# A change to a kernel

A Trainium2 kernel in raw Bass. Each change is traced through the code before it is run; then its result is given, and at the end why.

## The inputs

From the reference program:

~~~python
kernel_name = 'mk_early_fusion_d1_tok_img1024_r4_4831ce'
~~~

The reference program's inputs, by name, type and shape:

~~~text
x: float32 [16, 3, 96, 96]
txt: float32 [16, 32, 256]
L0_tok_cls_token: float32 [1, 1, 256]
L0_tok_cls_pos_embedding: float32 [1, 1, 256]
L0_tok_ln1_g: float32 [768]
L0_tok_ln1_b: float32 [768]
L0_tok_W: float32 [768, 256]
L0_tok_bias: float32 [256]
L0_tok_ln2_g: float32 [256]
L0_tok_ln2_b: float32 [256]
L0_attn_wq: float32 [256, 256]
L0_attn_wk: float32 [256, 256]
L0_attn_wv: float32 [256, 256]
L0_ffn_shared_up: float32 [1, 256, 1024]
L0_ffn_shared_down: float32 [1, 1024, 256]
L0_ffn_routed_up: float32 [8, 256, 1024]
L0_ffn_routed_down: float32 [8, 1024, 256]
L0_ffn_router_w: float32 [256, 8]
~~~

## The kernel

This version passes the check below. Parts that the changes do not touch are left out, as marked.

~~~python
from contextlib import ExitStack
import concourse.bass as bass
from concourse import mybir
F32 = mybir.dt.float32
F32R = mybir.dt.float32r
I32 = mybir.dt.int32
U32 = mybir.dt.uint32
ALU = mybir.AluOpType
ACT = mybir.ActivationFunctionType
AX = mybir.AxisListType
P = 128
NB, NPATCH, NTXT, D, F, NE = 16, 36, 32, 256, 1024, 8
SEQ = 1 + NPATCH + NTXT
T = NB * SEQ
PATCH = 768
EPS = 1e-5
KD = D // P
KF = F // P
TOK = 96
NTOK = NB * NPATCH // TOK
KP = PATCH // P
GB = 4
NG = NB // GB
GT = GB * SEQ
QSCALE = 1.0 / 16.0
NT = -(-T // P)
TPAD = NT * P
ROWS = [min(P, T - P * i) for i in range(NT)]
NBUF_FLAT = 3
LAG = 3
SG = 3
NSG = NT // SG
SN = SG * P
TILES = (2 * T - NE) // P + NE
XW = D + 5
C_TOK, C_EXP, C_GATE = D, D + 1, D + 3
CAP = -(-T // P)
RING = 3
EW = 2 * KD * F
UPW = KD * F
NX = NE + 1
S_VALID, S_RANK, S_THR, S_TILE = 0, NT, NT + NE, NT + NE + CAP
S_TOK = S_TILE + TILES
S_ONE = S_TOK + NT + 1
NSMALL = S_ONE + NE
def fusion_layer(nc, patches, txt, cls_token, cls_pos, ln1_gb, tok_w, tok_bias, ln2_g, ln2_b,
# ... lines 47 to 50 left out
    def sb(name, shape, dt=F32, where=ctx, side="left"):
        return where.enter_context(nc.sbuf_tensor(name, shape, dt, side=side))
    def sem(name):
        return ctx.enter_context(nc.semaphore(name))
    img_d = nc.dram_tensor("img_tokens", [NB * NPATCH, D], F32).ap()
    h2_d = nc.dram_tensor("h_after_attention", [T, D], F32).ap()
    slots_d = nc.dram_tensor("slots", [TILES * P, XW], F32).ap()
    with ctx:
# ... lines 59 to 91 left out
        ring0 = early.enter_context(nc.sbuf_tensor("ring0", [P, 2 * EW], F32))
# ... lines 93 to 98 left out
        wvs = ring0[:, n:n + KD * D].rearrange("p (k d) -> p k d", k=KD)
        xp = sb("xp", [TOK, NTOK, PATCH], where=early)
        lngb = sb("lngb", [P, 2, KP], where=early)
        xT = sb("xT", [P, 2, KP, TOK], where=early)
        tt = sb("tt", [TOK, 3, D], where=early)
        vecs = sb("vecs", [TOK, 3, D], where=early)
        tst = sb("tst", [TOK, 2 * NTOK, 12], where=early)
        tmv = sb("tmv", [TOK, 2 * NTOK, 2], where=early)
        trs = sb("trs", [TOK, 2 * NTOK], where=early)
        clsr = sb("clsr", [1, 3, D], where=early)
        wqk2 = sb("wqk2", [P, 2, 2, KD, D], F32R, where=early)
        wv2 = sb("wv2", [P, 2, KD, D], F32R, where=early)
        rope = sb("rope", [P, 2, SEQ], where=early)
        h = sb("h", [SEQ, NB, D], where=early)
        hn = sb("hn", [SEQ, GB, D], where=early)
# ... lines 114 to 117 left out
        hT = sb("hT", [P, 2, 2, KD, GT], F32R, where=early)
        qks = sb("qks", [P, 2, 2, GT], where=early)
        qsin = sb("qsin", [P, 2, 2, GT], where=early)
        qk = sb("qk", [P, 2, 2, GT], where=early)
        sc = sb("sc", [SEQ, GB, SEQ], where=early)
# ... lines 123 to 137 left out
        ps = ctx.enter_context(nc.psum_tensor("ps", [P, 8, 512], F32))
        patches_in = [sem(f"patches_in{i}") for i in range(NTOK)]
        tok_w_in, tok_vec_in, consts_in = sem("tok_w_in"), sem("tok_vec_in"), sem("consts_in")
        attn_w_in, cls_in, router_in = sem("attn_w_in"), sem("cls_in"), sem("router_in")
        s_dve = sem("dve_chain")
        s_pool = sem("pool_chain")
# ... lines 144 to 146 left out
        t_mm, t_stats2, t_rstd2, t_done = sem("t_mm"), sem("t_stats2"), sem("t_rstd2"), sem("t_done")
        cls_ready, first_in = sem("cls_ready"), sem("first_in")
        pe_in, rope_in, text_in = sem("pe_in"), sem("rope_in"), sem("text_in")
        img_out = [sem(f"img_out{i}") for i in range(NTOK)]
        h_in = [sem(f"h_in{i}") for i in range(NG)]
        a_stats, a_rstd, a_normed, a_tr, a_hT = (sem(n) for n in ("a_stats", "a_rstd", "a_normed", "a_tr", "a_hT"))
        a_norm_in, a_low, a_w = sem("a_norm_in"), sem("a_low"), sem("a_w")
        a_qks, a_sin = sem("a_qks"), sem("a_sin")
        a_qk, a_rope, a_v, a_vs = (sem(n) for n in ("a_qk", "a_rope", "a_v", "a_vs"))
        a_scores, a_sub, a_exp, a_pT, a_pTs = (sem(n) for n in ("a_scores", "a_sub", "a_exp", "a_pT", "a_pTs"))
# ... lines 157 to 179 left out
        def flat_tiles_after(g):
            return [i for i in range(NT) if needs[i] == g]
        flat_bank = [2 + i % 2 if needs[i] < NG - 1 else 4 + 2 * (i % 2) for i in range(NT)]
        hidden_bank, turned_bank = 2, 0
        up_bank, down_bank = (2, 3), (0, 1, 5)
        block = ctx.enter_context(nc.Block())
        def run_steps(eng, step):
            for s in range(-1, 3):
                step(s, s % 2, first=True, x=s >= 0, tr=s >= 0)
            pairs = (TILES - 2 - 3) // 2
            with eng.Fori(0, pairs) as i:
                for c in range(2):
                    step(2 * i + (3 + c), (3 + c) % 2)
            for s in range(3 + 2 * pairs, TILES + 1):
                step(s, s % 2, x=s + 2 < TILES, up=s + 1 < TILES, tr=s < TILES)
        @block.sync
        def _(sp):
            for i in range(NTOK):
                sp.dma_start(xp[:, i, :], patches[TOK * i:TOK * (i + 1), :]).then_inc(patches_in[i], 16)
            for n, v in enumerate((tok_bias, ln2_g, ln2_b)):
                sp.dma_start(vecs[:, n, :], v.partition_broadcast(TOK)).then_inc(tok_vec_in, 16)
            sp.dma_start(clsr[:, 0, :], cls_token).then_inc(cls_in, 16)
            sp.dma_start(clsr[:, 1, :], cls_pos).then_inc(cls_in, 16)
            sp.dma_start(pe[:, :, :], c_pe).then_inc(pe_in, 16)
            sp.dma_start(h[1 + NPATCH:SEQ, :, :], txt.rearrange("b s d -> s b d")).then_inc(text_in, 16)
            for n, w in enumerate((wq, wk)):
                sp.dma_start(wqk[:, n, :, :], w.rearrange("(k p) d -> p k d", p=P)).then_inc(attn_w_in, 16)
            sp.dma_start(wvs[:, :, :], wv.rearrange("(k p) d -> p k d", p=P)).then_inc(attn_w_in, 16)
            sp.dma_start(rope[:, :, :], c_rope).then_inc(rope_in, 16)
            sp.dma_start(small[:, :], c_small).then_inc(consts_in, 16)
            sp.dma_start(rw[:, :, :], router_w.rearrange("(k p) e -> p k e", p=P)).then_inc(router_in, 16)
            sp.wait_ge(cls_ready, 1)
            sp.dma_start(h[0:1, :, :], clsr[0:1, 2:3, :].to_broadcast([1, NB, D])).then_inc(text_in, 16)
            g = 0
            for i in range(NTOK):
                sp.wait_ge(t_done, i + 1)
                sp.dma_start(img_d[TOK * i:TOK * (i + 1), :], tt[:, i % 3, :]).then_inc(img_out[i], 16)
                while g < NG and NPATCH * GB * (g + 1) <= TOK * (i + 1):
                    for j in range(i + 1):
                        sp.wait_ge(img_out[j], 16)
                    sp.dma_start(h[1:1 + NPATCH, GB * g:GB * (g + 1), :],
                                 img_d[NPATCH * GB * g:NPATCH * GB * (g + 1), :].rearrange("(b s) d -> s b d", s=NPATCH)
                                 ).then_inc(h_in[g], 16)
                    g += 1
            sp.wait_ge(empty_row, 1)
            sp.dma_start(slots_d.rearrange("(t p) w -> p t w", p=P),
                         gact[:, 0:1, 0:XW].to_broadcast([P, TILES, XW])).then_inc(slots_init, 16)
            sp.dma_start(out[T:T + P, :], gact[:, 0, 0:D]).then_inc(slots_init, 16)
            for g in range(NG):
                sp.wait_ge(a_h2, g + 1)
                sp.dma_start(h2_d[GT * g:GT * (g + 1), :].rearrange("(b s) d -> s b d", s=SEQ),
                             h[:, GB * g:GB * (g + 1), :]).then_inc(h2_out[g], 16)
                sp.wait_ge(h2_out[g], 16)
                for i in flat_tiles_after(g + 1):
                    if i >= NBUF_FLAT:
                        sp.wait_ge(f_base, i - NBUF_FLAT + 1)
                        sp.wait_ge(f_normed, i - NBUF_FLAT + 1)
                    n = i % NBUF_FLAT
                    sp.dma_start(h2f[0:ROWS[i], n, :], h2_d[P * i:P * i + ROWS[i], :]).then_inc(f_in[n], 16)
            for q in range(NSG - 1):
                sp.wait_ge(s_base, SG * (q + 1))
                sp.dma_start(out[SN * q:SN * (q + 1), :].rearrange("(i p) d -> p i d", p=P),
                             base[:, SG * q:SG * (q + 1), :]).then_inc(base_out, 16)
            sp.wait_ge(slots_out, 16 * 2 * NT)
            for t in range(2):
                sp.dma_start(xg[:, t, :], slots_d[P * t:P * (t + 1), :]).then_inc(x_in[t], 16)
            with sp.Fori(0, (TILES - 3) // 2) as i:
                for c in range(2):
                    sp.wait_ge(x_tr, 2 * i + (1 + c))
                    sp.wait_ge(x_meta, 2 * i + (1 + c))
                    sp.dma_start(xg[:, c, :], slots_d[bass.ds(2 * P * i + P * (2 + c), P), :]).then_inc(x_in[c], 16)
            t = TILES - 1
            sp.wait_ge(x_tr, t - 1)
            sp.wait_ge(x_meta, t - 1)
            sp.dma_start(xg[:, t % 2, :], slots_d[P * t:P * (t + 1), :]).then_inc(x_in[t % 2], 16)
            sp.wait_ge(y_out, 16 * TILES)
        @block.gpsimd
        def _(pool):
            link_count = [0]
            def link(ins):
                link_count[0] += 1
                ins.then_inc(s_pool, 1)
                pool.wait_ge(s_pool, link_count[0])
            def load_weights(n):
                if n < 2 * NX:
                    if n >= 2:
                        pool.wait_ge(w_free, n - 1)
                    pool.dma_start(stage[:, n % 2, :], (w_up, w_dn)[n % 2][n // 2, :, :]).then_inc(w_in[n % 2], 16)
            def tiles_before(x):
                return pool.value_load(tend_int[0:1, x - 1:x], min_val=0, max_val=TILES)
            def split(x, part, c0, c1):
                pool.wait_ge(w_in[part], 16 * (x + 1))
                hi, lo = (ring[:, x % RING, v, UPW * part + c0:UPW * part + c1] for v in range(2))
                link(nc.gpsimd.tensor_scalar(hi, stage[:, part, c0:c1], 1.0, 0.0, ALU.mult, ALU.add))
                return nc.gpsimd.tensor_tensor(lo, stage[:, part, c0:c1], hi.bitcast(F32), ALU.subtract)
            def turn_done(x):
                pool.wait_ge(w_free, 2 * x + 2)
                pool.sem_inc(w_ready, 4)
            def prepare_half(x, part):
                if x > RING and part == 0:
                    pool.wait_ge(ffn_done, tiles_before(x - RING) + 1)
                    pool.sem_inc(slot_free, 1)
                elif x == RING and part == 0:
                    pool.wait_ge(ffn_done, 1)
                split(x, part, 0, UPW).then_inc(w_free, 1)
                if part == 1:
                    turn_done(x)
                load_weights(2 * x + part + 2)
            link(nc.gpsimd.memset(half_neg[:, :], -0.5))
            pool.sem_inc(half_ready, 1)
            nc.gpsimd.memset(hT_n[:, :, :, T:TPAD].bitcast(F32), 0.0).then_inc(pads, 1)
            def root(o, i, n, done):
                nc.gpsimd.tensor_tensor(o, i, half_neg[0:n, 0:o.shape[-1]], ALU.pow).then_inc(done, 1)
            def attention_root(g):
                pool.wait_ge(a_stats, g + 1)
                root(ars[:, g, :], amv[:, g, :, 1], SEQ, a_rstd)
            for k in range(NTOK + 4):
                if k < NTOK:
                    pool.wait_ge(t_stats, k + 1)
                    root(trs[:, k:k + 1], tmv[:, k, 1:2], TOK, t_rstd)
                if k == NTOK + 3:
                    attention_root(1)
                i = k - 4
                if 0 <= i < NTOK:
                    pool.wait_ge(t_norm2, i + 1)
                    o = tt[:, i % 3, :]
                    link(nc.gpsimd.tensor_tensor(o, o, vecs[:, 1, :], ALU.mult))
                    nc.gpsimd.tensor_tensor(o, o, pe[:, i, :], ALU.add).then_inc(t_done, 1)
                if k == NTOK + 1:
                    attention_root(0)
                i = k - 3
                if 0 <= i < NTOK:
                    pool.wait_ge(t_stats2, i + 1)
                    root(trs[:, NTOK + i:NTOK + i + 1], tmv[:, NTOK + i, 1:2], TOK, t_rstd2)
                if k == 3:
                    pool.wait_ge(tok_vec_in, 48)
                    pool.wait_ge(pe_in, 16)
                    link(nc.gpsimd.tensor_tensor(pe[:, :, :], pe[:, :, :],
                                                 vecs[:, 2:3, :].to_broadcast([TOK, NTOK, D]), ALU.add))
                    pool.wait_ge(cls_in, 32)
                    nc.gpsimd.tensor_tensor(clsr[:, 2, :], clsr[:, 0, :], clsr[:, 1, :], ALU.add).then_inc(cls_ready, 1)
                if k in (1, 2):
                    load_weights(k - 1)
            def attention_sin(g):
                if g == 0:
                    pool.wait_ge(rope_in, 16)
                if g >= 1:
                    pool.wait_ge(a_rope, g)
                for n in (1, 0):
                    pool.wait_ge(a_qks, 2 * g + 2 - n)
                    last = nc.gpsimd.tensor_tensor(
                        qsin[:, n, :, :].rearrange("p w (b s) -> p (w b) s", b=GB),
                        qks[:, n, :, :].rearrange("p w (b s) -> p (w b) s", b=GB),
                        rope[:, 1:2, :].to_broadcast([P, 2 * GB, SEQ]), ALU.mult)
                    last.then_inc(a_sin, 1)
            def flat_roots(g):
                for i in flat_tiles_after(g):
                    pool.wait_ge(f_stats, i + 1)
                    root(rs2[0:ROWS[i], i:i + 1], mv2[0:ROWS[i], i, 1:2], ROWS[i], f_rstd)
            def flat_bases(g):
                for i in flat_tiles_after(g):
                    pool.wait_ge(f_normed, i + 1)
                    r = ROWS[i]
                    nc.gpsimd.tensor_tensor(base[0:r, i, :], h2f[0:r, i % NBUF_FLAT, :], hx[0:r, i, 0:D],
                                            ALU.add).then_inc(f_base, 1)
            def shared_piece(n):
                part = n // 2
                last = split(0, part, UPW // 2 * (n % 2), UPW // 2 * (n % 2 + 1))
                if n % 2:
                    last.then_inc(w_free, 1)
                    if n == 3:
                        turn_done(0)
                    load_weights(part + 2)
            attention_root(2)
            attention_sin(0)
            pool.wait_ge(a_w, 1)
            pool.wait_ge(t_mm, NTOK)
            shared_piece(0)
            attention_root(3)
            for g in range(NG):
                if g + 1 < NG:
                    attention_sin(g + 1)
                if g < 3:
                    shared_piece(g + 1)
                flat_roots(g)
                flat_bases(g)
            pool.wait_ge(a_h2, NG)
            for g in range(NG):
                pool.wait_ge(h2_out[g], 16)
            split(1, 0, 0, UPW // 2)
            flat_roots(NG)
            split(1, 0, UPW // 2, UPW).then_inc(w_free, 1)
            load_weights(4)
            flat_bases(NG)
            prepare_half(1, 1)
            pool.wait_ge(slots_init, 32)
            pool.wait_ge(r_slots, 1)
            for i in range(NT):
                for k in range(2):
                    pool.indirect_dma_start(
                        slots_d, bass.IndirectOffsetOnAxis(ap=slot_i[0:ROWS[i], k, i:i + 1].bitcast(U32), axis=0),
                        hx[0:ROWS[i], i, :], None).then_inc(slots_out, 16)
            for x in range(2, NX):
                for part in range(2):
# ... lines 384 to 386 left out
            for t in range(TILES):
                if t >= 1:
                    pool.wait_ge(y_out, pool.value_load(additions[0:1, t:t + 1], min_val=16, max_val=16 * TILES))
                    pool.sem_inc(rows_free, 1)
                pool.wait_ge(y_ready, t + 1)
                pool.indirect_dma_start(out, bass.IndirectOffsetOnAxis(ap=dest[:, t:t + 1].bitcast(U32), axis=0),
                                        y_all[:, t, :], None, compute_op=ALU.add).then_inc(y_out, 16)
        @block.scalar
        def _(act):
# ... lines 396 to 401 left out
            for i in range(NTOK):
# ... lines 403 to 405 left out
                for c in range(KP):
                    last = nc.scalar.activation(xT[:, i % 2, c, :],
                                                ps[:, 2 * (i % 2) + c // 3, TOK * (c % 3):TOK * (c % 3 + 1)],
                                                ACT.Identity, bias=lngb[:, 1, c:c + 1], scale=lngb[:, 0, c:c + 1])
                last.then_inc(t_aff, 1)
            def attention_norm(g):
                act.wait_ge(a_rstd, g + 1)
                act.wait_ge(a_norm_in, g + 1)
                if g >= 1:
                    act.wait_ge(a_tr, g)
                for b in range(GB):
                    last = nc.scalar.activation(hn[:, b, :], h[:, GB * g + b, :], ACT.Identity,
                                                bias=anb[:, g, b:b + 1], scale=ars[:, g, b:b + 1])
                last.then_inc(a_normed, 1)
            def attention_copy(g):
                act.wait_ge(a_tr, g + 1)
                if g >= 2:
                    act.wait_ge(a_v, g - 1)
                nc.scalar.activation(hT[:, g % 2, 0, :, :], ps[:, 0:2, 0:GT], ACT.Copy).then_inc(a_hT, 1)
            def attention_halves(g):
                act.wait_ge(a_qk, g + 1)
                if g >= 1:
                    act.wait_ge(a_sin, 2 * g)
                    act.wait_ge(a_rope, g)
                for n in (1, 0):
                    nc.scalar.activation(qks[:, n, :, :], ps[:, 2 + 2 * n:4 + 2 * n, 0:GT], ACT.Copy).then_inc(a_qks, 1)
            def attention_values(g):
                act.wait_ge(a_v, g + 1)
                if g >= 2:
                    act.wait_ge(a_pv, g - 1)
                nc.scalar.activation(vv[:, g % 2, :, :].rearrange("p (a b) d -> p a (b d)", a=2),
                                     ps[0:SEQ, 6:8, :], ACT.Copy).then_inc(a_vs, 1)
            def attention_exp(g):
                act.wait_ge(a_sub, g + 1)
                if g >= 1:
                    act.wait_ge(a_pT, g)
                nc.scalar.activation(pr[:, :, :], sc[:, :, :], ACT.Exp, scale=QSCALE).then_inc(a_exp, 1)
            def flat_high(tiles):
                for i in tiles:
                    act.wait_ge(f_tr, i + 1)
                    nc.scalar.activation(hT_n[:, 0, :, P * i:P * i + ROWS[i]],
                                         ps[:, flat_bank[i], 0:KD * P].rearrange("p (k t) -> p k t", k=KD)[:, :, 0:ROWS[i]],
                                         ACT.Copy).then_inc(f_hi, 1)
            attention_norm(0)
            attention_copy(0)
            attention_norm(1)
            attention_halves(0)
            attention_values(0)
            attention_copy(1)
            attention_norm(2)
            for g in range(NG):
                attention_exp(g)
                if g == NG - 1:
                    flat_high(flat_tiles_after(g - 1))
                if g + 1 < NG:
                    attention_halves(g + 1)
                if g + 2 < NG:
                    attention_copy(g + 2)
                if g + 1 < NG:
                    flat_high(flat_tiles_after(g - 1))
                    attention_values(g + 1)
                if g + 3 < NG:
                    attention_norm(g + 3)
            def shared_act(n0, n1):
                for n in range(n0, n1):
                    act.wait_ge(s_up, n + 1)
                    if n >= 2:
                        act.wait_ge(s_lo, n - 1)
                    nc.scalar.activation(gact[:, n % 2, :], ps[:, up_bank[n % 2], 0:SN], ACT.Gelu).then_inc(s_act, 1)
            act.wait_ge(slots_init, 32)
            def logits_copy(q):
                act.wait_ge(l_turned, q + 1)
                nc.scalar.activation(lturn[:, SN * q:SN * (q + 1)], ps[0:NE, 7, 0:SN], ACT.Copy).then_inc(l_taken, 1)
            shared_act(0, 5)
            flat_high(flat_tiles_after(NG - 1))
            logits_copy(0)
            shared_act(5, 6)
            flat_high(flat_tiles_after(NG)[:-1])
            logits_copy(1)
# ... lines 485 to 490 left out
            def x_high(s, c, first=False):
                act.wait_ge(x_tr, s + 3)
                if not (first and s < 0):
                    act.wait_ge(e_up, 2 * s + 2)
                nc.scalar.activation(xgT[:, c, 0, :, :], ps[:, 4, 0:KD * P].rearrange("p (k t) -> p k t", k=KD),
                                     ACT.Copy).then_inc(x_hi, 1)
# ... lines 497 to 503 left out
            def step(s, c, first=False, x=True, up=True, tr=True):
                if x:
                    x_high(s, c, first)
                if up:
                    if not (first and s < 1):
                        act.wait_ge(e_tr, 2 * s)
                    for half in range(2):
# ... lines 511 to 513 left out
                if tr:
                    if not (first and s < 2):
                        act.wait_ge(ffn_done, s)
                    for half in range(2):
# ... lines 518 to 523 left out
        def _(te):
            def transpose(o, i, n):
                return nc.tensor.transpose(o, i, ident[0:n, 0:n])
            def ring_place(turn):
                return nc.s_assert_within(turn % 4, 0, RING - 1,
                                          skip_runtime_bounds_check_because="eplace is made of a place in the ring")
            te.wait_ge(first_in, 32)
            def tok_transposes(i):
                te.wait_ge(t_normed, i + 1)
                if i >= 2:
                    te.wait_ge(t_aff, i - 1)
                for c in range(KP):
                    last = transpose(ps[:, 2 * (i % 2) + c // 3, TOK * (c % 3):TOK * (c % 3 + 1)],
                                     xp[:, i, P * c:P * (c + 1)], TOK)
                last.then_inc(t_tr, 1)
            def tok_product(i):
                te.wait_ge(t_aff, i + 1)
                if i >= 2:
                    te.wait_ge(t_stats2, i - 1)
                for c in range(KP):
                    last = nc.tensor.matmul(ps[0:TOK, 4 + i % 2, 0:D], xT[:, i % 2, c, :], tw[:, c, :],
                                            start=c == 0, stop=c == KP - 1)
                last.then_inc(t_mm, 1)
# ... lines 547 to 552 left out
            def attention_transposes(g):
                te.wait_ge(a_normed, g + 1)
                if g >= 1:
                    te.wait_ge(a_low, g)
                if g >= 3:
                    te.wait_ge(a_h2, g - 2)
                for b in range(GB):
                    for c in range(KD):
                        last = transpose(ps[:, c, SEQ * b:SEQ * (b + 1)], hn[:, b, P * c:P * (c + 1)], SEQ)
                last.then_inc(a_tr, 1)
            def attention_qk(g):
                te.wait_ge(a_low, g + 1)
                if g == 0:
                    te.wait_ge(a_w, 1)
                    te.wait_ge(t_stats2, NTOK)
                else:
                    te.wait_ge(a_qks, 2 * g)
                for eo in (1, 0):
# ... lines 571 to 574 left out
                last.then_inc(a_qk, 1)
            def attention_v(g):
                if g >= 1:
                    te.wait_ge(a_sub, g)
                    te.wait_ge(a_pTs, g)
                for b in (2, 3, 0, 1):
                    last = split_product(ps[0:SEQ, 6 + b // 2, D * (b % 2):D * (b % 2 + 1)],
                                         [([hT[:, g % 2, v, c, SEQ * b:SEQ * (b + 1)] for v in range(2)],
                                           [wv2[:, v, c, :] for v in range(2)]) for c in range(KD)])
                last.then_inc(a_v, 1)
            def attention_scores(g):
                te.wait_ge(a_rope, g + 1)
                te.wait_ge(a_vs, g + 1)
                for b in range(GB):
                    for c in range(KD):
                        last = nc.tensor.matmul(ps[0:SEQ, 7, SEQ * b:SEQ * (b + 1)], qk[:, c, 0, SEQ * b:SEQ * (b + 1)],
                                                qk[:, c, 1, SEQ * b:SEQ * (b + 1)], start=c == 0, stop=c == KD - 1)
                last.then_inc(a_scores, 1)
            def attention_probs(g):
                te.wait_ge(a_exp, g + 1)
                for b in range(GB):
                    last = transpose(ps[0:SEQ, 6, SEQ * b:SEQ * (b + 1)], pr[:, b, :], SEQ)
                last.then_inc(a_pT, 1)
            def attention_out(g):
                te.wait_ge(a_pTs, g + 1)
                te.wait_ge(a_low, min(g + 3, NG))
                for b in range(GB):
                    last = nc.tensor.matmul(ps[0:SEQ, b // 2, D * (b % 2):D * (b % 2 + 1)], prT[:, b, :],
                                            vv[:, g % 2, b, :], start=True, stop=True)
                last.then_inc(a_pv, 1)
            def flat_transposes(tiles):
                for i in tiles:
                    te.wait_ge(f_normed, i + 1)
                    if flat_bank[i] >= 2:
                        te.wait_ge(a_qks, 2 * NG)
                    if flat_bank[i] == 6:
                        te.wait_ge(a_pTs, NG)
                    if i >= 2:
                        te.wait_ge(f_lo, i - 1)
                    for c in range(KD):
                        last = transpose(ps[:, flat_bank[i], P * c:P * c + ROWS[i]],
                                         hx[0:ROWS[i], i, P * c:P * (c + 1)], ROWS[i])
                    last.then_inc(f_tr, 1)
            def x_transposes(s, c, first=False):
                te.wait_ge(x_in[c], 8 * s + (32 - 8 * c))
                if not (first and s < -1):
                    te.wait_ge(x_lo, s + 2)
                for k in range(KD):
                    last = transpose(ps[:, 4, P * k:P * (k + 1)], xg[:, c, P * k:P * (k + 1)], P)
                last.then_inc(x_tr, 1)
            def x_transposes(s, c, first=False):
                te.wait_ge(x_in[c], 8 * s + (32 - 8 * c))
                if not (first and s < -1):
                    te.wait_ge(x_lo, s + 2)
                for k in range(KD):
                    last = transpose(ps[:, 4, P * k:P * (k + 1)], xg[:, c, P * k:P * (k + 1)], P)
                last.then_inc(x_tr, 1)
            def split_product(o, pairs):
                for n, (a, b) in enumerate(pairs):
                    nc.tensor.matmul(o, a[0], b[0], start=n == 0, stop=False)
                    nc.tensor.matmul(o, a[0], b[1], start=False, stop=False)
                    last = nc.tensor.matmul(o, a[1], b[0], start=False, stop=n == len(pairs) - 1)
                return last
            def router(q):
                te.wait_ge(a_sub, NG)
                te.wait_ge(rws_ready, 1)
                te.wait_ge(f_lo, SG * (q + 1))
                if q >= 1:
                    te.wait_ge(l_taken, q)
                split_product(ps[0:NE, 7, 0:SN],
                              [([rws[:, v, c, :] for v in range(2)],
                                [hT_n[:, v, c, SN * q:SN * (q + 1)] for v in range(2)])
                               for c in range(KD)]).then_inc(l_turned, 1)
            def router_turn():
                te.wait_ge(l_taken, NSG)
                for i in range(NT):
                    last = transpose(ps[:, 7, SN + NE * i:SN + NE * (i + 1)], lturn[:, P * i:P * (i + 1)], NE)
                last.then_inc(logits, 1)
            def shared_up(n0, n1):
                for n in range(n0, n1):
                    q, f = n // KF, n % KF
                    te.wait_ge(f_lo, SG * (q + 1))
                    if n >= 2:
                        te.wait_ge(s_act, n - 1)
                    split_product(ps[:, up_bank[n % 2], 0:SN],
                                  [([ring[:, 0, v, F * c + P * f:F * c + P * (f + 1)] for v in range(2)],
                                    [hT_n[:, v, c, SN * q:SN * (q + 1)] for v in range(2)]) for c in range(KD)]
                                  ).then_inc(s_up, 1)
            def shared_down(n0, n1):
                for n in range(n0, n1):
# ... lines 665 to 670 left out
                    for j in range(SG):
                        a = [hid[:, v, f, P * j:P * (j + 1)] for v in range(2)]
                        b = [ring[:, 0, v, UPW + D * f:UPW + D * (f + 1)] for v in range(2)]
                        for m, (x, y) in enumerate(((0, 0), (0, 1), (1, 0))):
                            last = nc.tensor.matmul(ps[:, down_bank[j], 0:D], a[x], b[y], start=f == 0 and m == 0,
                                                    stop=f == KF - 1 and m == 2)
                    last.then_inc(s_down, 1)
            def shared_steps(n0, n1):
                for n in range(n0, n1):
                    shared_up(n, n + 1)
                    shared_down(n - LAG, n - LAG + 1)
            attention_transposes(0)
            attention_qk(0)
            attention_v(0)
            attention_transposes(1)
            attention_scores(0)
            for g in range(NG - 1):
                attention_qk(g + 1)
                attention_probs(g)
                if g + 2 < NG:
                    attention_transposes(g + 2)
                flat_transposes(flat_tiles_after(g - 1))
                attention_v(g + 1)
                attention_out(g)
                attention_scores(g + 1)
            flat_transposes(flat_tiles_after(NG - 2))
            attention_probs(NG - 1)
            te.wait_ge(w_ready, 4)
            te.wait_ge(f_lo, len([i for i in range(NT) if needs[i] < NG - 1]))
            shared_up(0, 1)
            attention_out(NG - 1)
            shared_up(1, 3)
            te.wait_ge(pads, 1)
            shared_steps(3, 5)
            flat_transposes(flat_tiles_after(NG - 1))
            router(0)
            shared_steps(5, 7)
            flat_transposes(flat_tiles_after(NG)[:-1])
            router(1)
            flat_transposes(flat_tiles_after(NG)[-1:])
            shared_steps(7, 8)
# ... lines 712 to 717 left out
            for i in range(NT):
                last = nc.tensor.matmul(ps[:, 6, NE * (i + 1):NE * (NT + 1)].rearrange("p (n e) -> p n e", e=NE), ones,
                                        rsel[:, NE * i:NE * (i + 1)].unsqueeze(1).to_broadcast([P, NT - i, NE]),
                                        start=False, stop=i == NT - 1)
            last.then_inc(r_prefix, 1)
# ... lines 723 to 730 left out
            te.wait_ge(s_down, NSG * KF)
            te.sem_inc(ffn_done, 1)
            def step(s, c, first=False, x=True, up=True, tr=True):
                if x:
                    x_transposes(s, c, first)
                if up:
                    te.wait_ge(x_lo, s + 2)
                    if first and s == -1:
                        turn = first_turn
                    else:
                        turn = te.value_load(eplace[0:1, bass.ds(s + 1, 1)], min_val=4, max_val=4 * NX + RING)
                    te.wait_ge(w_ready, turn + 1)
                    place = ring_place(turn)
                    w = ring[:, bass.ds(place, 1), :, :].rearrange("p a v n -> p (a v) n")
                    for half in range(2):
                        if not (first and s < 0):
                            te.wait_ge(e_act, 2 * s + (1 + half))
                        split_product(ps[:, hidden_bank + half, :],
# ... lines 749 to 751 left out
                if tr:
                    if first and s == 0:
                        te.wait_ge(s_base, NT)
                    for half in range(2):
                        te.wait_ge(e_act, 2 * s + (1 + half))
                        if not (first and s < 1):
                            te.wait_ge(e_lo, 2 * s + (half - 1))
                        for k in range(4):
                            f = 4 * half + k
                            last = transpose(ps[:, turned_bank + half, P * k:P * (k + 1)], hg[:, c, P * f:P * (f + 1)], P)
                        last.then_inc(e_tr, 1)
                if not (first and s < 1):
                    te.wait_ge(e_lo, 2 * s)
                    if not (first and s < 2):
                        te.wait_ge(y_ready, s - 1)
                    turn = te.value_load(eplace[0:1, bass.ds(s - 1, 1)], min_val=4, max_val=4 * NX + RING)
# ... lines 768 to 775 left out
        def _(dve):
            v = nc.vector
            link_count = [0]
            def link(ins):
                link_count[0] += 1
                ins.then_inc(s_dve, 1)
                dve.wait_ge(s_dve, link_count[0])
            def tok_stats(i):
                dve.wait_ge(patches_in[i], 16)
                for j in range(2):
                    last = v.bn_stats(tst[:, i, 6 * j:6 * j + 6], xp[:, i, 384 * j:384 * (j + 1)])
                link(last)
                link(v.bn_aggr(tmv[:, i, :], tst[:, i, :]))
                v.tensor_scalar(tmv[:, i, 1:2], tmv[:, i, 1:2], EPS, None, ALU.add).then_inc(t_stats, 1)
            def tok_norm(i):
                dve.wait_ge(t_rstd, i + 1)
                v.tensor_scalar(xp[:, i, :], xp[:, i, :], tmv[:, i, 0:1], trs[:, i:i + 1], ALU.subtract,
                                ALU.mult).then_inc(t_normed, 1)
            def tok_stats2(i):
                dve.wait_ge(t_mm, i + 1)
                if i == 0:
                    dve.wait_ge(tok_vec_in, 48)
                if i >= 3:
                    dve.wait_ge(img_out[i - 3], 16)
                n = NTOK + i
                link(v.tensor_tensor(tt[:, i % 3, :], ps[0:TOK, 4 + i % 2, 0:D], vecs[:, 0, :], ALU.add))
                link(v.bn_stats(tst[:, n, 0:6], tt[:, i % 3, :]))
                link(v.bn_aggr(tmv[:, n, :], tst[:, n, 0:6]))
                v.tensor_scalar(tmv[:, n, 1:2], tmv[:, n, 1:2], EPS, None, ALU.add).then_inc(t_stats2, 1)
            def tok_norm2(i):
                dve.wait_ge(t_rstd2, i + 1)
                v.tensor_scalar(tt[:, i % 3, :], tt[:, i % 3, :], tmv[:, NTOK + i, 0:1], trs[:, NTOK + i:NTOK + i + 1],
                                ALU.subtract, ALU.mult).then_inc(t_norm2, 1)
            cos = rope[:, 0:1, :].to_broadcast([P, 2 * GB, SEQ])
            def attention_front(g):
                dve.wait_ge(h_in[g], 16)
                if g == 0:
                    dve.wait_ge(text_in, 32)
                for b in range(GB):
                    last = v.bn_stats(ast[:, g, b, :], h[:, GB * g + b, :])
                link(last)
                for b in range(GB):
                    last = v.bn_aggr(amv[:, g, b, :], ast[:, g, b, :])
                link(last)
                v.tensor_scalar(amv[:, g, :, 1], amv[:, g, :, 1], EPS, None, ALU.add).then_inc(a_stats, 1)
            def attention_bias(g):
                dve.wait_ge(a_rstd, g + 1)
                v.scalar_tensor_tensor(out=anb[:, g, :], in0=amv[:, g, :, 0], scalar=-1.0, in1=ars[:, g, :],
                                       op0=ALU.mult, op1=ALU.mult).then_inc(a_norm_in, 1)
            def attention_low(g):
                dve.wait_ge(a_hT, g + 1)
                v.tensor_tensor(hT[:, g % 2, 1, :, :], ps[:, 0:2, 0:GT], hT[:, g % 2, 0, :, :].bitcast(F32),
                                ALU.subtract).then_inc(a_low, 1)
            def attention_weights():
                dve.wait_ge(attn_w_in, 48)
                v.tensor_copy(wqk2[:, 0, :, :, :], wqk[:, :, :, :])
                link(v.tensor_copy(wv2[:, 0, :, :], wvs[:, :, :]))
                v.tensor_tensor(wqk2[:, 1, :, :, :], wqk[:, :, :, :], wqk2[:, 0, :, :, :].bitcast(F32), ALU.subtract)
                v.tensor_tensor(wv2[:, 1, :, :], wvs[:, :, :], wv2[:, 0, :, :].bitcast(F32),
                                ALU.subtract).then_inc(a_w, 1)
            def attention_rope(g):
                if g == 0:
                    dve.wait_ge(rope_in, 16)
                else:
                    dve.wait_ge(a_scores, g)
                wide = lambda x: x.rearrange("p w (b s) -> p (w b) s", b=GB)
                for n in (1, 0):
                    dve.wait_ge(a_qks, 2 * g + 2 - n)
                    last = v.tensor_tensor(wide(qk[:, n, :, :]), wide(qks[:, n, :, :]), cos, ALU.mult)
                link(last)
                if 1 <= g < NG - 1:
                    attention_low(g + 1)
                dve.wait_ge(a_sin, 2 * g + 1)
                link(v.tensor_tensor(qk[:, 0, :, :], qk[:, 0, :, :], qsin[:, 1, :, :], ALU.add))
                dve.wait_ge(a_sin, 2 * g + 2)
                v.tensor_tensor(qk[:, 1, :, :], qk[:, 1, :, :], qsin[:, 0, :, :], ALU.subtract).then_inc(a_rope, 1)
            def attention_softmax(g):
                dve.wait_ge(a_scores, g + 1)
                s3 = ps[0:SEQ, 7, 0:GT].rearrange("p (b s) -> p b s", b=GB)
                link(v.tensor_reduce(asm[:, 0, :], s3, AX.X, ALU.max))
                if g >= 1:
                    dve.wait_ge(a_exp, g)
                v.tensor_tensor(sc[:, :, :], s3, asm[:, 0, :].unsqueeze(2).to_broadcast([SEQ, GB, SEQ]),
                                ALU.subtract).then_inc(a_sub, 1)
            def attention_sums(g):
                dve.wait_ge(a_exp, g + 1)
                link(v.tensor_reduce(asm[:, 1, :], pr[:, :, :], AX.X, ALU.add))
                link(v.reciprocal(asm[:, 2, :], asm[:, 1, :]))
            def attention_probs(g):
                dve.wait_ge(a_pT, g + 1)
                if g >= 1:
                    dve.wait_ge(a_pv, g)
                v.tensor_copy(prT[:, :, :], ps[0:SEQ, 6, 0:GT].rearrange("p (b s) -> p b s", b=GB)).then_inc(a_pTs, 1)
            def attention_end(g):
                dve.wait_ge(a_pv, g + 1)
                for b in range(GB):
                    last = v.scalar_tensor_tensor(
                        out=h[:, GB * g + b, :], in0=ps[0:SEQ, b // 2, D * (b % 2):D * (b % 2 + 1)],
                        scalar=asm[:, 2, b:b + 1], in1=h[:, GB * g + b, :], op0=ALU.mult, op1=ALU.add)
                last.then_inc(a_h2, 1)
            def flat_stats(i):
                r = ROWS[i]
                dve.wait_ge(f_in[i % NBUF_FLAT], 16 * (i // NBUF_FLAT + 1))
                link(v.bn_stats(st2[0:r, i, :], h2f[0:r, i % NBUF_FLAT, :]))
                link(v.bn_aggr(mv2[0:r, i, :], st2[0:r, i, :]))
                v.tensor_scalar(mv2[0:r, i, 1:2], mv2[0:r, i, 1:2], EPS, None, ALU.add).then_inc(f_stats, 1)
            def flat_norm(i):
                r = ROWS[i]
                dve.wait_ge(f_rstd, i + 1)
                v.tensor_scalar(hx[0:r, i, 0:D], h2f[0:r, i % NBUF_FLAT, :], mv2[0:r, i, 0:1], rs2[0:r, i:i + 1], ALU.subtract,
                                ALU.mult).then_inc(f_normed, 1)
            def flat_low(tiles):
                for i in tiles:
                    r = ROWS[i]
                    dve.wait_ge(f_hi, i + 1)
                    cols = slice(P * i, P * i + r)
                    v.tensor_tensor(hT_n[:, 1, :, cols],
                                    ps[:, flat_bank[i], 0:KD * P].rearrange("p (k t) -> p k t", k=KD)[:, :, 0:r],
                                    hT_n[:, 0, :, cols].bitcast(F32), ALU.subtract).then_inc(f_lo, 1)
            for k in range(NTOK + 4):
                if k < NTOK:
                    tok_stats(k)
                if 0 <= k - 1 < NTOK:
                    tok_norm(k - 1)
                if k == NTOK + 3:
                    attention_low(0)
                if 0 <= k - 4 < NTOK:
                    tok_norm2(k - 4)
                if k == NTOK + 1:
                    attention_front(0)
                if 0 <= k - 3 < NTOK:
                    tok_stats2(k - 3)
                if k == NTOK:
                    attention_weights()
                if k == NTOK + 1:
                    attention_bias(0)
            attention_front(1)
            attention_bias(1)
            dve.wait_ge(consts_in, 16)
            link(v.memset(gact[:, 0, 0:XW], 0.0))
            v.memset(gact[:, 0, C_EXP:C_EXP + 2], -1.0)
            v.tensor_copy(gact[:, 0, C_TOK:C_TOK + 1], small[:, S_TOK + NT:S_TOK + NT + 1]).then_inc(empty_row, 1)
            v.tensor_copy(hx[:, :, C_TOK], small[:, S_TOK:S_TOK + NT])
            dve.wait_ge(router_in, 16)
            link(v.tensor_copy(rws[:, 0, :, :], rw[:, :, :]))
            v.tensor_tensor(rws[:, 1, :, :], rw[:, :, :], rws[:, 0, :, :].bitcast(F32), ALU.subtract).then_inc(rws_ready, 1)
            def shared_parts(n0, n1):
                for n in range(n0, n1):
                    q, f = n // KF, n % KF
                    dve.wait_ge(s_act, n + 1)
                    if q >= 1:
                        dve.wait_ge(s_down, n - KF + 1)
                    link(v.tensor_copy(hid[:, 0, f, :], gact[:, n % 2, :]))
                    v.tensor_tensor(hid[:, 1, f, :], gact[:, n % 2, :], hid[:, 0, f, :].bitcast(F32),
                                    ALU.subtract).then_inc(s_lo, 1)
            def shared_end(i0, i1):
                for i in range(i0, i1):
                    dve.wait_ge(s_down, KF * (i // SG + 1))
                    dve.wait_ge(f_base, i + 1)
                    r = ROWS[i]
                    v.tensor_tensor(base[0:r, i, :], base[0:r, i, :], ps[0:r, down_bank[i % SG], 0:D], ALU.add).then_inc(s_base, 1)
            attention_front(2)
            attention_rope(0)
# ... lines 939 to 976 left out
            n3 = lambda a: a.rearrange("p (n e) -> p n e", e=NE)
            over_e = lambda a: a.unsqueeze(2).to_broadcast([P, NT, NE])
            rank = small[:, S_RANK:S_RANK + NE].unsqueeze(1).to_broadcast([P, NT, NE])
            dve.wait_ge(logits, 1)
            lg = n3(ps[:, 7, SN:SN + NT * NE])
            link(v.tensor_reduce(rsm[:, 0, :], lg, AX.X, ALU.max))
            v.tensor_tensor(n3(rout[:, 0, :]), lg, over_e(rsm[:, 0, :]), ALU.subtract).then_inc(r_sub, 1)
            dve.wait_ge(r_exp, 1)
            link(v.tensor_reduce(rsm[:, 1, :], n3(rout[:, 1, :]), AX.X, ALU.add))
            link(v.reciprocal(rsm[:, 2, :], rsm[:, 1, :]))
            link(v.tensor_tensor(n3(rout[:, 2, :]), n3(rout[:, 1, :]), over_e(rsm[:, 2, :]), ALU.mult))
            for k in range(2):
                pk, gk = rout[:, 2 + k, :], rsm[:, 3 + k, :]
                pick = rpick[:, k, :]
                link(v.tensor_reduce(gk, n3(pk), AX.X, ALU.max))
                link(v.tensor_tensor(n3(rout[:, 4, :]), n3(pk), over_e(gk), ALU.is_equal))
                link(v.tensor_tensor(n3(rout[:, 4, :]), n3(rout[:, 4, :]), rank, ALU.mult))
                link(v.tensor_reduce(rsm[:, 5 + k, :], n3(rout[:, 4, :]), AX.X, ALU.max))
                link(v.tensor_tensor(n3(pick), over_e(rsm[:, 5 + k, :]), rank, ALU.is_equal))
                if k == 0:
                    link(v.scalar_tensor_tensor(out=rout[:, 3, :], in0=pick, scalar=-2.0, in1=pk,
                                                op0=ALU.mult, op1=ALU.add))
            link(v.tensor_tensor(rsel[:, 0:NE * NT], rpick[:, 0, :], rpick[:, 1, :], ALU.add))
            v.memset(rsel[:, NE * NT:], 0.0)
            link(v.tensor_tensor(n3(rsel[:, 0:NE * NT]), n3(rsel[:, 0:NE * NT]),
                                 over_e(small[:, S_VALID:S_VALID + NT]), ALU.mult))
            for k in range(2):
                v.tensor_copy(hx[:, :, C_GATE + k], rsm[:, 3 + k, :])
                last = v.tensor_scalar(hx[:, :, C_EXP + k], rsm[:, 5 + k, :], -1.0, float(NE), ALU.mult, ALU.add)
            last.then_inc(r_mask, 1)
            shared_parts(KF, KF + 1)
# ... lines 1008 to 1011 left out
            c3 = rcmp[:, :].rearrange("p (e k) -> p e k", k=CAP)
            link(v.tensor_tensor(c3, rtab[:, 0, :].unsqueeze(2).to_broadcast([P, NE, CAP]),
                                 small[:, S_THR:S_THR + CAP].unsqueeze(1).to_broadcast([P, NE, CAP]), ALU.is_gt))
            link(v.tensor_reduce(rtab[:, 1, :], c3, AX.X, ALU.add))
# ... lines 1016 to 1034 left out
            link(v.tensor_scalar(ekeep[:, 1, :], etab[0:1, :], 5.0, 5.0, ALU.mult, ALU.add))
            v.tensor_tensor(eplace[:, :], ekeep[:, 0, :], ekeep[:, 1, :], ALU.add).then_inc(r_tiles, 1)
            shared_parts(KF + 4, 2 * KF + 2)
            shared_end(SG, 2 * SG)
            def x_low(s, c, first=False):
                dve.wait_ge(x_in[c], 8 * s + (32 - 8 * c))
                et = etab[:, bass.ds(s + 2, 1)]
                if not (first and s < 0):
                    dve.wait_ge(x_meta, s + 1)
                v.scalar_tensor_tensor(out=junk[:, c, :], in0=xg[:, c, C_EXP:C_EXP + 2], scalar=et,
                                       in1=xg[:, c, C_GATE:C_GATE + 2], op0=ALU.is_equal, op1=ALU.mult,
                                       accum_out=gate[:, bass.ds(s + 2, 1)])
                v.tensor_copy(dest[:, bass.ds(s + 2, 1)], xg[:, c, C_TOK:C_TOK + 1]).then_inc(x_meta, 1)
                dve.wait_ge(x_hi, s + 3)
                v.tensor_tensor(xgT[:, c, 1, :, :], ps[:, 4, 0:KD * P].rearrange("p (k t) -> p k t", k=KD),
                                xgT[:, c, 0, :, :].bitcast(F32), ALU.subtract).then_inc(x_lo, 1)
# ... lines 1051 to 1059 left out
            link(v.tensor_tensor(ytab[:, 0, :], ytab[:, 0, :], ytab[:, 1, :], ALU.max))
            v.tensor_scalar(additions[:, :], ytab[:, 0, :], 1.0, 16.0, ALU.max, ALU.mult).then_inc(r_additions, 1)
            def step(s, c, first=False, x=True, up=True, tr=True):
                if x:
# ... lines 1064 to 1071 left out
                if not (first and s < 1):
                    dve.wait_ge(ffn_done, s + 1)
                    dve.wait_ge(x_meta, s)
                    v.tensor_scalar(y_all[:, bass.ds(s - 1, 1), :].rearrange("p a d -> p (a d)"), ps[:, 5, 0:D],
                                    gate[:, bass.ds(s - 1, 1)], None, ALU.mult).then_inc(y_ready, 1)
            run_steps(dve, step)
def kernel(**inputs):
# ... lines 1079 to 1102 left out
    rope = np.stack([np.cos(angle), np.sin(angle)], 1).astype(f32)
# ... lines 1104 to 1114 left out
    for name, v in arrays.items():
        data[f"in_{name}"] = np.ascontiguousarray(v)
        args[name] = nc.dram_tensor(f"in_{name}", v.shape, F32, kind="ExternalInput").ap()
    args["out"] = nc.dram_tensor("out_tokens", (T + P, D), F32, kind="ExternalOutput").ap()
# ... lines 1119 to 1122 left out
~~~

## The check

Each version is built for the chip and then run in the instruction-level simulator with its race detector on. The run must end, and the outputs must be finite and agree with the reference within bounds. A version can fail by a data race, a semaphore race, a deadlock, NaN or inf, wrong values, a read of memory that it has not written, or a refusal by the build. The simulator fills memory that was never written with NaN and refuses most reads of bytes that still belong to an earlier tile.

## Change 1, to the kernel above

~~~diff
--- before.py
+++ after.py
@@ -196,11 +196,11 @@
         def _(sp):
             for i in range(NTOK):
                 sp.dma_start(xp[:, i, :], patches[TOK * i:TOK * (i + 1), :]).then_inc(patches_in[i], 16)
+            sp.dma_start(pe[:, :, :], c_pe).then_inc(pe_in, 16)
             for n, v in enumerate((tok_bias, ln2_g, ln2_b)):
                 sp.dma_start(vecs[:, n, :], v.partition_broadcast(TOK)).then_inc(tok_vec_in, 16)
             sp.dma_start(clsr[:, 0, :], cls_token).then_inc(cls_in, 16)
             sp.dma_start(clsr[:, 1, :], cls_pos).then_inc(cls_in, 16)
-            sp.dma_start(pe[:, :, :], c_pe).then_inc(pe_in, 16)
             sp.dma_start(h[1 + NPATCH:SEQ, :, :], txt.rearrange("b s d -> s b d")).then_inc(text_in, 16)
             for n, w in enumerate((wq, wk)):
                 sp.dma_start(wqk[:, n, :, :], w.rearrange("(k p) d -> p k d", p=P)).then_inc(attn_w_in, 16)
@@ -297,6 +297,13 @@
                 if k < NTOK:
                     pool.wait_ge(t_stats, k + 1)
                     root(trs[:, k:k + 1], tmv[:, k, 1:2], TOK, t_rstd)
+                if k == 3:
+                    pool.wait_ge(tok_vec_in, 48)
+                    pool.wait_ge(pe_in, 16)
+                    link(nc.gpsimd.tensor_tensor(pe[:, :, :], pe[:, :, :],
+                                                 vecs[:, 2:3, :].to_broadcast([TOK, NTOK, D]), ALU.add))
+                    pool.wait_ge(cls_in, 32)
+                    nc.gpsimd.tensor_tensor(clsr[:, 2, :], clsr[:, 0, :], clsr[:, 1, :], ALU.add).then_inc(cls_ready, 1)
                 if k == NTOK + 3:
                     attention_root(1)
                 i = k - 4
@@ -311,13 +318,6 @@
                 if 0 <= i < NTOK:
                     pool.wait_ge(t_stats2, i + 1)
                     root(trs[:, NTOK + i:NTOK + i + 1], tmv[:, NTOK + i, 1:2], TOK, t_rstd2)
-                if k == 3:
-                    pool.wait_ge(tok_vec_in, 48)
-                    pool.wait_ge(pe_in, 16)
-                    link(nc.gpsimd.tensor_tensor(pe[:, :, :], pe[:, :, :],
-                                                 vecs[:, 2:3, :].to_broadcast([TOK, NTOK, D]), ALU.add))
-                    pool.wait_ge(cls_in, 32)
-                    nc.gpsimd.tensor_tensor(clsr[:, 2, :], clsr[:, 0, :], clsr[:, 1, :], ALU.add).then_inc(cls_ready, 1)
                 if k in (1, 2):
                     load_weights(k - 1)
             def attention_sin(g):
@@ -327,6 +327,9 @@
                     pool.wait_ge(a_rope, g)
                 for n in (1, 0):
                     pool.wait_ge(a_qks, 2 * g + 2 - n)
+                    if g == 0 and n == 0:
+                        pool.sem_inc(a_sin, 1)
+                        break
                     last = nc.gpsimd.tensor_tensor(
                         qsin[:, n, :, :].rearrange("p w (b s) -> p (w b) s", b=GB),
                         qks[:, n, :, :].rearrange("p w (b s) -> p (w b) s", b=GB),
@@ -359,9 +362,11 @@
             for g in range(NG):
                 if g + 1 < NG:
                     attention_sin(g + 1)
-                if g < 3:
+                if g < NG - 2:
                     shared_piece(g + 1)
                 flat_roots(g)
+                if g == NG - 2:
+                    shared_piece(g + 1)
                 flat_bases(g)
             pool.wait_ge(a_h2, NG)
             for g in range(NG):
@@ -454,16 +459,16 @@
             attention_copy(1)
             attention_norm(2)
             for g in range(NG):
-                attention_exp(g)
                 if g == NG - 1:
                     flat_high(flat_tiles_after(g - 1))
+                attention_exp(g)
                 if g + 1 < NG:
                     attention_halves(g + 1)
                 if g + 2 < NG:
                     attention_copy(g + 2)
                 if g + 1 < NG:
+                    attention_values(g + 1)
                     flat_high(flat_tiles_after(g - 1))
-                    attention_values(g + 1)
                 if g + 3 < NG:
                     attention_norm(g + 3)
             def shared_act(n0, n1):
@@ -689,8 +694,8 @@
                 attention_probs(g)
                 if g + 2 < NG:
                     attention_transposes(g + 2)
+                attention_v(g + 1)
                 flat_transposes(flat_tiles_after(g - 1))
-                attention_v(g + 1)
                 attention_out(g)
                 attention_scores(g + 1)
             flat_transposes(flat_tiles_after(NG - 2))
@@ -806,7 +811,7 @@
                 dve.wait_ge(t_rstd2, i + 1)
                 v.tensor_scalar(tt[:, i % 3, :], tt[:, i % 3, :], tmv[:, NTOK + i, 0:1], trs[:, NTOK + i:NTOK + i + 1],
                                 ALU.subtract, ALU.mult).then_inc(t_norm2, 1)
-            cos = rope[:, 0:1, :].to_broadcast([P, 2 * GB, SEQ])
+            cos, sin = (rope[:, n:n + 1, :].to_broadcast([P, 2 * GB, SEQ]) for n in range(2))
             def attention_front(g):
                 dve.wait_ge(h_in[g], 16)
                 if g == 0:
@@ -842,6 +847,8 @@
                 for n in (1, 0):
                     dve.wait_ge(a_qks, 2 * g + 2 - n)
                     last = v.tensor_tensor(wide(qk[:, n, :, :]), wide(qks[:, n, :, :]), cos, ALU.mult)
+                if g == 0:
+                    last = v.tensor_tensor(wide(qsin[:, 0, :, :]), wide(qks[:, 0, :, :]), sin, ALU.mult)
                 link(last)
                 if 1 <= g < NG - 1:
                     attention_low(g + 1)
@@ -905,10 +912,9 @@
                     attention_front(0)
                 if 0 <= k - 3 < NTOK:
                     tok_stats2(k - 3)
-                if k == NTOK:
-                    attention_weights()
                 if k == NTOK + 1:
                     attention_bias(0)
+                    attention_weights()
             attention_front(1)
             attention_bias(1)
             dve.wait_ge(consts_in, 16)
~~~

### Trace

1. Hunks in diff order.
 - sync: the `pe` load (`pe_in`) is issued before the `vecs` and `clsr` loads.
 - gpsimd, token loop: the `k == 3` block (`pe`, `clsr`, `cls_ready`) moves ahead of the `tt` work and the second root.
 - `attention_sin(0)`: at n = 0 the multiply is replaced by `pool.sem_inc(a_sin, 1)` and `break`.
 - gpsimd group loop: `shared_piece(3)` comes after `flat_roots(2)`.
 - scalar: `flat_high` precedes `attention_exp(3)`; `attention_values` precedes `flat_high`.
 - tensor: `attention_v(g + 1)` precedes `flat_transposes`.
 - vector: a new `sin` view; group 0 writes `qsin[:, 0]` itself; `attention_weights()` moves from k = 6 to k = 7.

2. Is the `pe` move safe? `pe_in` has one DMA and one target, 16. `vecs` still counts 48 and `clsr` 32. No wait depends on the order of these loads. Closed.

3. Does the `k == 3` block lose an operand? It waits for 48, 16 and 32, all from sync loads issued before sync's first wait (`cls_ready`). The first reader of the summed `pe` is `pe[:, i, :]` at k = 4, and the add is inside `link`. The `s_pool` numbers are counted at trace time in issue order. Closed.

4. Group 0 on Vector: `rope_in` is waited at g = 0, and `a_qks` reaches 2 before `qks[:, 0]` is read. The new multiply has the shapes of the cos multiply, with SBUF operands starting at partition 0. It becomes `last`, so `link(last)` orders it before the subtract that reads `qsin[:, 0]`. GpSimd next writes that half at g = 1, after `wait_ge(a_rope, 1)`. Closed for the data of half 0.

5. What does `a_sin` mean in group 0? Half 1: GpSimd waits `a_qks >= 1`, issues the `qsin[:, 1]` multiply, and `last.then_inc(a_sin, 1)` fires on completion. Half 0: GpSimd waits `a_qks >= 2`, then `pool.sem_inc(a_sin, 1)`. Does anything hold that increment until the multiply ends? Its only wait is on Scalar's second copy, which Scalar issues straight after the first without needing `a_sin` at g = 0. The Trainium skill (PSUM page) states that semaphore ops execute on the sequencer, which waits only for earlier instructions to be dispatched, not to complete. There is no `link` between, whereas `link(nc.gpsimd.memset(half_neg...))` precedes `pool.sem_inc(half_ready, 1)`.

6. Size of the window: each half has 2 * 276 = 552 elements per partition. The Trainium skill's GPSIMD page gives about 2.6 cycles per element for a two-input op, near 1.2 us. Scalar's second copy from PSUM, by the VectorE page's cost table, is about (172 + 552) / 1.2, near 0.6 us. The bare increment can therefore come first.

7. Consumer: `dve.wait_ge(a_sin, 2 * g + 1)` is `>= 1` at g = 0, followed by the add reading `qsin[:, 1]`. Value 1 can come from the multiply or from the bare increment. In the second case the wait does not prove that `qsin[:, 1]` is written. The `link(last)` before it covers Vector's own work only. The later wait for 2 needs both increments, but follows the add. This is a wait that different increments can meet; the unordered read of `qsin[:, 1]` is its consequence.

8. Later groups: at g = 1 both increments are completions, values 3 and 4, and `a_rope >= 1` is waited first, which implies 2 was reached. g = 3 gives 7 and 8. The fault is confined to group 0.

9. `shared_piece(3)`: pieces run 0, 1, 2, then 3 at g = 2 after `flat_roots(2)`; all four still run. `turn_done(0)` waits for `w_free` 2, given by pieces 1 and 3. No printed line before the piece needs it.

10. Scalar and Tensor swaps: `attention_v` writes banks 6 and 7, the early flat tiles banks 2 and 3. At g = 2, `flat_transposes` waits for `a_qks` 8, which comes from `attention_halves(3)`, before both swapped calls on Scalar. `attention_values(3)` needs `attention_v(3)`, now issued earlier. For `flat_high` before `attention_exp(3)`, Vector's order is in left-out lines, so a cycle there cannot be settled.

11. `attention_weights` at k = 7 still precedes `attention_low(0)` at k = 9; `a_w` guards both `attention_qk(0)` and the `ring0` overwrite. Closed.

12. Ranking: the ambiguous `a_sin` value of step 7 follows from printed lines and arises early, in group 0. A deadlock from the Scalar swap is only possible. The forecast is a semaphore race on `a_sin`, with the data race on `qsin[:, 1]` behind it as the alternative report.

Verdict before the run: it fails with a semaphore race (chance of passing: 6 in 100).

### Result

The version failed with a semaphore race.

~~~text
SemaphoreRace: DVE (I-4091) waits for semaphore $149 a_sin >= 1, which can be met by Pool (I-255) (incremented it to 1) and also by Pool (I-257) (incremented it to 2): on hardware the wait may pass after either.
~~~

## Trying a fix

Steps 5 and 7 found it: I-255 is GpSimd's `qsin[:, 1]` multiply, I-257 the bare `pool.sem_inc(a_sin, 1)`, either meeting Vector's `a_sin >= 1`. The bare increment must follow the multiply's completion; a GpSimd wait before it supplies that and keeps every count.

~~~diff
--- before.py
+++ after.py
@@ -329,4 +329,5 @@
                     pool.wait_ge(a_qks, 2 * g + 2 - n)
                     if g == 0 and n == 0:
+                        pool.wait_ge(a_sin, 1)
                         pool.sem_inc(a_sin, 1)
                         break
~~~

Only the multiply can bring `a_sin` to 1 now, so the bare increment is ordered after the one that Vector's first wait counts. The multiply needs only `a_qks >= 1`, so the new wait closes no cycle, and the totals 2, 4, 6, 8 stay. The remaining risk is a deadlock that the race hid: the moved `attention_v` and `flat_high` calls meet Vector's order in left-out lines. A pass is likely. Chance of passing: 83 in 100.

The patched version passed the check.

The run confirms the cause and the added wait cures the fault; the patched version was not run on a chip. GpSimd gives up moving past its half 1 multiply before that ends. A wait of the kind in `link`, on `s_pool`, was not tried. "needs only `a_qks >= 1`" is false: `pool.wait_ge(rope_in, 16)` comes first at g = 0. Sync issues that load before its first wait, so this closes no cycle either. The deadlock left open over left-out lines did not occur; no moved hunk was tested alone.

## Why change 1 failed

The deciding rule is the Trainium skill's PSUM page: the sequencer waits for earlier instructions to be dispatched, not completed. By that rule the add could also read too early on a chip; no chip run is shown. An increment outside a wait's count is safe once ordered after the wait or after the increments counted. Before the change both were attached to multiplies on one queue.

The trace in hindsight. The forecast was right, by the right cause. Step 5 decided it, setting a bare sequencer increment beside one attached to a multiply; step 7 carried it to the wait that the message names. The numbers of step 6 hold when recounted: 2 * 276 = 552 elements, about 1.2 us against 0.6 us.

Step 10 rested on left-out Vector lines and left a Scalar deadlock open. The patched version keeps that swap and the others and ends its run, so the simulator shows no such deadlock. The data race named in step 12 as the alternative was not reported. In the patched version Vector's first wait on `a_sin` proves that the multiply has ended, so the add reads a written `qsin[:, 1]`.

To carry over. When a change adds, moves or replaces an increment, check each lower-valued wait on that semaphore: the increment is safe once ordered after that wait, or after the increments that the wait counts. Following a compute instruction on the same queue does not give a bare `sem_inc` that order, since the instruction may still be running.
